# One weighted graph aggregation and three graph attention layers with layer normalisation

A Trainium2 kernel in raw Bass, and a series of changes to it. Each change is traced through the code, then its result is given.

Each of four layers has an edge phase over 25 chunks of 2048 edges and a node phase over 100 units of four node tiles. In the edge phase Pool gathers source rows by indirect DMA, ScalarE scales them into a four-slot `msg` ring, and PE multiplies `msg` by one-hot matrices that DVE builds in `hot`, so that sums form in two PSUM windows which DVE adds into `nodes`. A sum that runs over a chunk boundary is formed by PE in `carry_ps`, and DVE adds it to the first row of the next chunk. The node phase transposes, projects and normalises the units through `unit_loop`. Every engine runs its own instruction stream, and counting semaphores such as `hot_done`, `win_done`, `add_done`, `msg_done` and `gat_in` order the engines.

## The inputs

The reference program's inputs, by name, type and shape:

~~~text
x: float32 [50000, 64]
src: int32 [50000]
dst: int32 [50000]
edge_attr_32: float32 [50000, 32]
edge_weight: float32 [50000]
L0_gnn_W: float32 [64, 64]
L0_gnn_b: float32 [64]
L1_gnn_W_emb: float32 [32, 64]
L1_gnn_b_emb: float32 [64]
L1_gnn_Wl: float32 [3, 64, 64]
L1_gnn_bl: float32 [3, 64]
L1_gnn_Wr: float32 [3, 64, 64]
L1_gnn_br: float32 [3, 64]
L1_gnn_We: float32 [3, 64, 64]
L1_gnn_att: float32 [3, 64]
L1_gnn_bias: float32 [3, 64]
~~~

## The kernel

This version passes the check below. Parts that the changes do not touch are left out, as marked.

~~~python
from contextlib import ExitStack
import numpy as np
import concourse.bass as bass
from concourse import mybir
F32 = mybir.dt.float32
BF16 = mybir.dt.bfloat16
I32 = mybir.dt.int32
I16 = mybir.dt.int16
ALU = mybir.AluOpType
ACT = mybir.ActivationFunctionType
AX = mybir.AxisListType.X
ds = bass.ds
P = 128
N = 50000
E = 50000
C = 64
R = 32
GAT = 3
LAYERS = 1 + GAT
CH = 16
NCH = -(-E // (P * CH))
ET = NCH * CH
NT = ET
ROWS = ET * P
NTR = -(-N // P)
STEPS = 7
PAIRS = 2 * STEPS
ROUNDS = -(-(ET + NTR - 1) // PAIRS)
K = ROUNDS * PAIRS
W = 68
WGT, LAST, MAXI = C, C + 1, C + 2
SELP = 100
SELQ = ET // SELP
QUAD = 4
QCH = CH // QUAD
UNITS = NT // QUAD
BIG = 1e30
FAR = 1 << 17
SLOPE = 0.2
EPS = 1e-5
PROJ = 3 * C
def w(eng, sem, value):
    if not isinstance(value, int) or value > 0:
        eng.wait_ge(sem, value)
def waits_apart(eng, reached, *waits):
    known = [(sem, v if isinstance(v, int) else eng.to_reg(v)) for sem, v in waits]
    eng.wait_ge(reached, 1)
    for sem, v in known:
        if not isinstance(v, int) or v > 0:
            eng.wait_ge(sem, v)
def chunk_loop(eng, body, layer):
    peeled = 1 if layer == 0 else 0
    body(0, 0)
    for it in range(peeled):
        for k in range(1, 5):
            body(it, k)
    with eng.Fori(peeled, (NCH - 1) // 4) as it:
        for k in range(1, 5):
            body(it, k)
def unit_loop(eng, stages):
    def turn(four, r):
        for s, stage in enumerate(stages):
            if stage is None:
                continue
            if isinstance(four, int) and not 0 <= 4 * four + r - s < UNITS:
                continue
            stage(4 * four + (r - s), (r - s) % 4, four + (r - s) // 4 + 1)
    peeled = -(-(len(stages) - 1) // 4)
    for x in range(peeled):
        for r in range(4):
            turn(x, r)
    with eng.Fori(peeled, UNITS // 4) as it:
        for r in range(4):
            turn(it, r)
    for r in range(len(stages) - 1):
        turn(UNITS // 4, r)
def build(nc, io):
    ctx = ExitStack()
    with ctx:
        def sb(name, shape, dt=F32):
            return ctx.enter_context(nc.sbuf_tensor(name, shape, dt))
        def sem(name):
            return ctx.enter_context(nc.semaphore(name))
        def dram(name, shape, dt=F32):
            return nc.dram_tensor(name, shape, dt, kind="Internal").ap()
# ... lines 86 to 88 left out
        def unit_rows(tab, u):
            return tab.rearrange("(t p) c -> p t c", p=P)[:, ds(QUAD * u, QUAD), :]
# ... lines 91 to 137 left out
        def part(at, n, shape, rows=P):
            v = region[0:rows, at:at + n]
            names = " ".join("abcd"[:len(shape)])
            return v.rearrange(f"p ({names}) -> p {names}", **dict(zip("abcd", shape)))
# ... lines 142 to 149 left out
        bank = [ctx.enter_context(nc.psum_tensor(f"bank{i}", [P, 512], F32)) for i in range(8)]
# ... lines 151 to 179 left out
        HALF = E // 8
# ... lines 181 to 218 left out
        HK = K // 2
        N_LOADS = 28
# ... lines 221 to 279 left out
        EVEN = [(NCH + 1) // 2, NCH // 2]
        def gath_target(layer, it, k, q):
            kk = k + NCH * layer
            uses = 2 * it + kk // 2 + 1
            if layer == 0:
                return uses * 16 * QUAD
            return 16 * QUAD * EVEN[kk % 2] + (uses - EVEN[kk % 2]) * 32 * QUAD
        block = ctx.enter_context(nc.Block())
        @block.sync
        def _(sp):
            def load(to, frm):
                sp.dma_start(to, frm).then_inc(loads, 16)
            load(last_i, io["tile_last"])
            load(rows_i[:, 0], io["row_dst"].rearrange("(q p) l -> p q l", p=SELP))
# ... lines 294 to 314 left out
            def edge_phase(layer):
                def idx(it, k):
                    kk = k + NCH * layer
                    w(sp, msg_done, 4 * it + kk - 3)
                    sp.dma_start(edge_idx[:, kk % 4], io["edge_idx"][ds(4 * it + k, 1)].rearrange(
                        "o p a t -> (o p) a t")).then_inc(idx_in[kk % 4], 16)
                def body(it, k):
                    idx(it, k)
                    if layer == 0:
                        return
                    for q in range(QCH):
                        n = 4 * (4 * it + k + NCH * (layer - 1)) + q
                        w(sp, z_done, n - 3)
                        sp.dma_start(attr[:, q, :], io["attr_t"][:, ds((4 * it + k) * CH * P + q * 512, 512)]
                                     ).then_inc(attr_in[q], 16)
                if layer:
                    for s in range(4):
                        sp.wait_ge(row_out[s], PER_LAYER * layer)
                        sp.wait_ge(norm_out[s], PER_LAYER // 2)
                    sp.wait_ge(s_score, UNITS * layer)
                chunk_loop(sp, body, layer)
            def node_phase(layer):
                n0 = UNITS * layer
                cur = (layer - 1) % 2
                nxt = layer % 2
                def fetch(u, s, n):
                    if layer == 0:
                        w(sp, y_done, u - 3)
                        sp.dma_start(loaded[:, s], unit_rows(io["x"], u)).then_inc(row_in[s], 16)
                    else:
                        w(sp, self_part, UNITS * (layer - 1) + u - 3)
                        sp.dma_start(loaded[:, s], unit_rows(xl_tab[cur], u)).then_inc(row_in[s], 16)
                    if layer == GAT:
                        w(sp, res_added, 2 * (u - 3))
                        sp.dma_start(projected[:, s, :, 0:C], unit_rows(x1_tab, u)).then_inc(res_in[s], 16)
                def store_norm(u, s, n):
                    sp.wait_ge(norm_done, (0 if layer == 0 else UNITS) + u + 1)
                    to = x1_tab if layer == 0 else io["out"]
                    sp.dma_start(unit_rows(to, u), h[:, s]).then_inc(norm_out[s], 16)
                def store_proj(u, s, n):
                    sp.wait_ge(proj_copied, 2 * (n0 + u + 1))
                    sp.dma_start(unit_rows(xl_tab[nxt], u), projected[:, s, :, 0:C]).then_inc(row_out[s], 16)
                    sp.dma_start(unit_rows(xr_tab[nxt], u), projected[:, s, :, C:2 * C]).then_inc(row_out[s], 16)
                sp.wait_ge(add_done[1], ROUNDS * (layer + 1) + 1)
                if layer == 0:
                    unit_loop(sp, [fetch, None, None, store_norm, None, store_proj])
                elif layer < GAT:
                    unit_loop(sp, [fetch, None, store_proj])
                else:
                    unit_loop(sp, [fetch, None, None, store_norm])
            for layer in range(LAYERS):
                edge_phase(layer)
                node_phase(layer)
            for s in range(4):
                sp.wait_ge(norm_out[s], PER_LAYER)
        @block.gpsimd
        def _(pool):
            g = nc.gpsimd
            g.memset(ident[:, :], 0.0).then_inc(consts, 1)
            g.memset(zeros_b[:, :], 0.0).then_inc(consts, 1)
            g.memset(zero_row[:, :], 0.0).then_inc(consts, 1)
            g.memset(ones_b, 1.0).then_inc(consts, 1)
            g.memset(mean_c, 0.0).then_inc(consts, 1)
            g.iota(iota_i, pattern=[[1, P]], base=0, channel_multiplier=0).then_inc(consts, 1)
            g.iota(pid_i, pattern=[[0, 1]], base=0, channel_multiplier=1).then_inc(consts, 1)
            g.iota(tile_i, pattern=[[SELP, SELQ]], base=0, channel_multiplier=1).then_inc(consts, 1)
            g.iota(chunk_k, pattern=[[CH, NCH]], base=CH, channel_multiplier=0).then_inc(consts, 1)
            g.iota(round_i, pattern=[[0, NCH], [PAIRS, ROUNDS]], base=PAIRS,
                   channel_multiplier=0).then_inc(consts, 1)
            g.iota(k_i, pattern=[[1, K]], base=0, channel_multiplier=0).then_inc(consts, 1)
            pool.wait_ge(consts, 11)
            g.affine_select(out=ident[:, :], in_=ident[:, :], compare_op=ALU.not_equal, fill=1.0,
                            base=0, pattern=[[-1, P]], channel_multiplier=1).then_inc(consts, 1)
            pool.wait_ge(consts, 12)
            g.memset(mean_c[R:R + 1, C:C + 1], 1.0).then_inc(consts, 1)
            pool.wait_ge(prep_v, PV["all"])
            def edge_phase(layer):
                table = io["x"] if layer == 0 else xl_tab[(layer - 1) % 2]
                def body(it, k):
                    kk = k + NCH * layer
                    waits_apart(pool, consts, (idx_in[kk % 4], 16 * (it + kk // 4 + 1)),
                                (msg_done, 4 * it + kk - 1))
                    for t in range(CH):
                        q = (kk % 2) * QCH + t // QUAD
                        pool.indirect_dma_start(
                            gathered[:, kk % 2, t, :], None, table,
                            bass.IndirectOffsetOnAxis(edge_idx[:, kk % 4, 0, t:t + 1], 0),
                        ).then_inc(gat_in[q], 16)
                        if layer:
                            pool.indirect_dma_start(
                                gathered_r[:, kk % 2, t, :], None, xr_tab[(layer - 1) % 2],
                                bass.IndirectOffsetOnAxis(edge_idx[:, kk % 4, 1, t:t + 1], 0),
                            ).then_inc(gat_in[q], 16)
                if layer:
                    for s in range(4):
                        pool.wait_ge(row_out[s], PER_LAYER * layer)
                        pool.wait_ge(norm_out[s], PER_LAYER // 2)
                    pool.wait_ge(s_score, UNITS * layer)
                chunk_loop(pool, body, layer)
            def node_phase(layer):
                n0 = UNITS * (layer - 1)
                def clear(u, s, n):
                    if layer == 0:
                        pool.wait_ge(copy_done, u + 1)
                    else:
                        pool.wait_ge(edge_part, n0 + u + 1)
                    g.tensor_copy(nodes[:, ds(QUAD * u, QUAD), :],
                                  zero_row[:, None, :].to_broadcast([P, QUAD, W])).then_inc(cleared, 1)
                def self_share(u, s, n):
                    pool.wait_ge(row_in[s], 16 * ((UNITS // 4) * layer + n))
                    w(pool, h_done, n0 + u - 3)
                    g.tensor_tensor(t_self[:, s], loaded[:, s],
                                    c_self[:, ds(QUAD * u, QUAD)][:, :, None].to_broadcast([P, QUAD, C]),
                                    ALU.mult).then_inc(self_part, 1)
                if layer == 0:
                    unit_loop(pool, [None, clear, None, None, None, None])
                else:
                    pool.wait_ge(coef_v, 10 * layer)
                    unit_loop(pool, [self_share, clear if layer < GAT else None,
                                     None] + [None] * (layer == GAT))
            for layer in range(LAYERS):
# ... lines 436 to 438 left out
        def _(pe):
# ... lines 440 to 452 left out
            pe.wait_ge(prep_v, PV["fold"])
            mm(bank[4][0:R, 0:1], fold, attr_sum, start=True, stop=True)
            for n in range(GAT):
                last = mm(bank[5][0:R + 1, n * C:(n + 1) * C], emb_t, we_in[:, n, :], start=True, stop=True)
            last.then_inc(prep_t, 1)
            pe.wait_ge(prep_v, PV["we"])
            for n in range(GAT):
                last = mm(bank[6][0:C + 1, n * C:(n + 1) * C], mean_c, we[:, n, :], start=True, stop=True)
            last.then_inc(prep_t, 1)
            def rounds(layer, c):
                lo = pe.value_load(round_tab[0:1, ds(c, 1)], min_val=0, max_val=ROUNDS)
                hi = pe.value_load(round_tab[0:1, ds(c + 1, 1)], min_val=0, max_val=ROUNDS)
                with pe.Fori(lo, hi) as r:
                    g = r + (ROUNDS * layer + 1)
                    for b in range(2):
                        _, ring = nc.values_load_multi_w_load_instructions(
                            pair_tab[0:1, ds(r, 1), b, 0:STEPS].rearrange("p a b -> p (a b)"),
                            engines=(PE,), min_val=0, max_val=4 * CH - 1)
                        _, off = nc.values_load_multi_w_load_instructions(
                            pair_tab[0:1, ds(r, 1), 2 + b, 0:STEPS].rearrange("p a b -> p (a b)"),
                            engines=(PE,), min_val=0, max_val=STEPS - 1)
                        pe.wait_ge(add_done[b], g)
                        mm(win_ps[b][:, 0:STEPS * W], zeros_b[:, 0:P], zeros_b[:, 0:STEPS * W],
                           start=True, stop=True, skip_group_check=True)
                        pe.wait_ge(hot_done[b], g + 1)
                        for s in range(STEPS):
                            last = mm(win_ps[b][:, ds(off[s] * W, W)], hot[b][:, s, :],
                                      msg[:, ds(ring[s], 1), :].rearrange("p o w -> p (o w)"),
                                      start=False, stop=True, skip_group_check=True)
                        last.then_inc(win_done[b], 1)
            def carry(layer, it, k):
                kk = k + NCH * layer
                n = 4 * it + kk
                if isinstance(it, int) and k == 0:
                    pe.wait_ge(msg_done, n + 1)
                w(pe, carried, 4 * it + k + (NCH - 1) * layer)
                pe.wait_ge(cross_done, n + 1)
                for t in range(CH):
                    last = mm(carry_ps[0:1, 0:W], cross_ring[:, kk % 2, t:t + 1],
                              msg[:, (k % 4) * CH + t, :], start=t == 0, stop=t == CH - 1)
                last.then_inc(carry_done, 1)
            def edge_phase(layer):
                def scores(it, k):
                    kk = k + NCH * layer
                    n1 = 4 * it + k + NCH * (layer - 1)
                    for q in range(QCH):
                        nq = 4 * n1 + q
                        slot = kk % 2 * QCH + q
                        pe.wait_ge(gat_in[slot], gath_target(layer, it, k, q))
                        pe.wait_ge(attr_in[q], 16 * (n1 + 1))
                        w(pe, leaky_done, nq - 1)
                        z = z_ps[q % 2]
                        rows = slice(q * QUAD, (q + 1) * QUAD)
                        mm(z[:, 0:QUAD * C], ident[:, :], gathered[:, kk % 2, rows, :].rearrange("p a b -> p (a b)"),
                           start=True, stop=True, skip_group_check=True)
                        mm(z[:, 0:QUAD * C], ident[:, :], gathered_r[:, kk % 2, rows, :].rearrange("p a b -> p (a b)"),
                           start=False, stop=True, skip_group_check=True)
                        for t in range(QUAD):
                            last = mm(z[:, t * C:(t + 1) * C], attr[:, q, t * P:(t + 1) * P],
                                      we[:, layer - 1, :], start=False, stop=t == QUAD - 1,
                                      skip_group_check=True)
                        last.then_inc(z_done, 1)
                    waits_apart(pe, consts, (score_done, QCH * (n1 + 1)))
                    tr(tr_ps[0:CH, 0:P], score[:, kk % 2, :], ident[:, :]).then_inc(score_t, 1)
                    waits_apart(pe, consts, (scans, 2 * (n1 + 1)))
                    tr(row_ps[0:1, 0:CH], scan_f[:, P - 1:P], ident[0:CH, 0:CH])
                    tr(row_ps[0:1, CH:2 * CH], scan_b[:, 0:1], ident[0:CH, 0:CH]).then_inc(ends_t, 1)
                    waits_apart(pe, consts, (rows_done, 3 * (n1 + 1)))
                    tr(row_ps[0:CH, 32:33], fwd_row[:, kk % 2, 0:CH], ident[0:1, 0:1])
                    tr(row_ps[0:CH, 33:34], bwd_row[:, 1:CH + 1], ident[0:1, 0:1]).then_inc(rows_t, 1)
                    waits_apart(pe, consts, (max_done, n1 + 1))
                    tr(row_ps[:, 64:64 + CH], seg_max[:, :], ident[0:CH, 0:CH]).then_inc(max_t, 1)
                def body(it, k):
                    if layer:
                        scores(it, k)
                    if not (isinstance(it, int) and k == 0):
                        rounds(layer, 4 * it + k - 1)
                    carry(layer, it, k)
                if layer:
                    pe.wait_ge(proj_copied, 2 * UNITS * layer)
                chunk_loop(pe, body, layer)
                rounds(layer, NCH - 1)
            def node_phase(layer):
                n0 = UNITS * layer
                def f_transpose(u, s, n):
                    waits_apart(pe, consts, (copy_done, u + 1), (f_t_copied, u - 1), (h_t_copied, u - 3))
                    for t in range(QUAD):
                        last = tr(ht_ps[s % 2][0:C, t * P:(t + 1) * P], h[:, s, t, :], ident[:, :])
                    last.then_inc(f_t, 1)
                def y(u, s, n):
                    pe.wait_ge(f_t_copied, u + 1)
                    pe.wait_ge(row_in[s], 16 * n)
                    w(pe, center_done, u - 1)
                    mm(y_ps[s % 2][:, 0:QUAD * C], ident[:, :], loaded[:, s].rearrange("p a b -> p (a b)"),
                       start=True, stop=True, skip_group_check=True)
                    for t in range(QUAD):
                        last = mm(y_ps[s % 2][:, t * C:(t + 1) * C], h_t[:, s, t * P:(t + 1) * P], w0[:, :],
                                  start=False, stop=True, skip_group_check=True)
                    last.then_inc(y_done, 1)
                def h_transpose(u, s, n):
                    if layer == 0:
                        other = min(u + 3, UNITS) if isinstance(u, int) else u + 3
                        waits_apart(pe, consts, (norm_done, u + 1), (f_t_copied, other), (h_t_copied, u - 1))
                    else:
                        waits_apart(pe, consts, (h_done, n0 - UNITS + u + 1), (h_t_copied, n0 + u - 1))
                    for t in range(QUAD):
                        last = tr(ht_ps[s % 2][0:C, t * P:(t + 1) * P], h[:, s, t, :], ident[:, :])
                    last.then_inc(h_t_done, 1)
                def project(u, s, n):
                    pe.wait_ge(h_t_copied, n0 + u + 1)
                    w(pe, proj_copied, 2 * (n0 + u - 1))
                    for t in range(QUAD):
                        last = mm(pj_ps[2 * (s % 2) + t // 2][:, t % 2 * PROJ:(t % 2 + 1) * PROJ],
                                  h_t[:, s, t * P:(t + 1) * P], pw[:, layer, :],
                                  start=t % 2 == 0, stop=t % 2 == 1, skip_group_check=True)
                    last.then_inc(proj_done, 1)
                pe.wait_ge(add_done[1], ROUNDS * (layer + 1) + 1)
                if layer == 0:
                    unit_loop(pe, [f_transpose, y, None, h_transpose, project, None])
                elif layer < GAT:
                    unit_loop(pe, [h_transpose, project, None])
            for layer in range(LAYERS):
                edge_phase(layer)
                node_phase(layer)
        @block.scalar
        def _(act):
            a = nc.scalar.activation
            act.wait_ge(prep_v, PV["all"])
            def edge_phase(layer):
                def body(it, k):
                    kk = k + NCH * layer
                    n = 4 * it + kk
                    n1 = n - NCH
                    ring = (k % 4) * CH
                    if layer:
                        for q in range(QCH):
                            nq = 4 * n1 + q
                            act.wait_ge(z_done, nq + 1)
                            w(act, leaky_done, nq - 1)
                            a(relu_z[:, q % 2], z_ps[q % 2][:, 0:QUAD * C].rearrange("p (t c) -> p t c", t=QUAD),
                              ACT.Relu, scale=1.0 - SLOPE).then_inc(relu_done, 1)
                        act.wait_ge(arg_done, n1 + 1)
                        w(act, carried, 4 * it + k - 1 + (NCH - 1) * layer)
                        a(rescale[:, :], neg_arg[:, :], ACT.Exp, scale=-1.0).then_inc(rescale_done, 1)
                        act.wait_ge(less_done, n1 + 1)
                        w(act, carry_done, n - 1)
                        a(msg[:, ring:ring + CH, WGT], less_max[:, :], ACT.Exp).then_inc(exp_done, 1)
                        act.wait_ge(exp_done, n1 + 1)
                        for t in range(CH):
                            last = a(msg[:, ring + t, 0:C], gathered[:, kk % 2, t, :], ACT.Copy,
                                     scale=msg[:, ring + t, WGT:WGT + 1])
                    else:
                        w(act, carry_done, n - 1)
                        for t in range(CH):
                            if t % QUAD == 0:
                                act.wait_ge(gat_in[kk % 2 * QCH + t // QUAD],
                                            gath_target(0, it, k, t // QUAD))
                            last = a(msg[:, ring + t, 0:C], gathered[:, kk % 2, t, :], ACT.Copy,
                                     scale=weight[:, ds((4 * it + k) * CH + t, 1)])
                    last.then_inc(msg_done, 1)
                if layer:
                    act.wait_ge(win_done[1], ROUNDS * layer + 1)
                chunk_loop(act, body, layer)
            def node_phase(layer):
                n0 = UNITS * layer
                ln0 = 0 if layer == 0 else UNITS
                def copy_sums(u, s, n):
                    w(act, h_t_done, u - 3)
                    w(act, norm_out[s], 16 * (n - 1))
                    a(h[:, s], nodes[:, ds(QUAD * u, QUAD), 0:C], ACT.Copy).then_inc(copy_done, 1)
                def f_copy(u, s, n):
                    act.wait_ge(f_t, u + 1)
                    w(act, proj_done, u - 3)
                    a(h_t[0:C, s, :], ht_ps[s % 2][0:C, :], ACT.Copy).then_inc(f_t_copied, 1)
                def square(u, s, n):
                    act.wait_ge(center_done, ln0 + u + 1)
                    w(act, var_done, ln0 + u - 1)
                    a(leaky[:, s % 2], h[:, s], ACT.Square).then_inc(square_done, 1)
                    act.wait_ge(var_done, ln0 + u + 1)
                    a(stat[:, s, 2], stat[:, s, 1], ACT.Sqrt, bias=eps_c[:, 0:1], scale=1.0 / C).then_inc(dev_done, 1)
                def h_copy(u, s, n):
                    act.wait_ge(h_t_done, n0 + u + 1)
                    w(act, proj_done, n0 + u - 3)
                    if layer:
                        a(h_t[0:C, s, :], ht_ps[s % 2][0:C, :], ACT.Relu,
                          bias=bias_c[:, layer - 1:layer]).then_inc(h_t_copied, 1)
                    else:
                        act.wait_ge(y_done, u + 1)
                        a(h_t[0:C, s, :], ht_ps[s % 2][0:C, :], ACT.Copy).then_inc(h_t_copied, 1)
                def proj_copy(u, s, n):
                    act.wait_ge(proj_done, n0 + u + 1)
                    w(act, s_leaky, n0 + u - 3)
                    w(act, row_out[s], PER_LAYER * layer + 32 * (n - 1))
                    for b in range(2):
                        a(projected[:, s, 2 * b:2 * b + 2, :],
                          pj_ps[2 * (s % 2) + b][:, 0:2 * PROJ].rearrange("p (t c) -> p t c", t=2),
                          ACT.Copy).then_inc(proj_copied, 1)
                if layer:
                    act.wait_ge(coef_v, 10 * (layer - 1) + 4)
                    a(c_edge[:, :], c_edge[:, :], ACT.Exp).then_inc(coef_a, 1)
                    a(c_self[:, :], c_self[:, :], ACT.Exp).then_inc(coef_a, 1)
                else:
                    act.wait_ge(add_done[1], ROUNDS + 1)
                    act.wait_ge(msg_done, NCH)
                if layer == 0:
                    unit_loop(act, [copy_sums, f_copy, square, h_copy, proj_copy, None])
                elif layer < GAT:
                    unit_loop(act, [h_copy, proj_copy, None])
                else:
                    unit_loop(act, [None, square, None, None])
            for layer in range(LAYERS):
                edge_phase(layer)
                node_phase(layer)
        @block.vector
        def _(dve):
            v = nc.vector
            step = [0]
            def seq(ins):
                step[0] += 1
                ins.then_inc(prep_v, 1)
                dve.wait_ge(prep_v, step[0])
            dve.wait_ge(loads, 16 * N_LOADS)
            dve.wait_ge(consts, 13)
            seq(v.tensor_copy(iota_f[:, :], iota_i))
            seq(v.tensor_copy(part_id[:, :], pid_i))
# ... lines 678 to 749 left out
            seq(v.tensor_tensor(ccol[:, 1], cols_i[:, 2], cols_i[:, 3], ALU.is_equal))
            seq(v.tensor_tensor(crosses[:, :], ccol[:, 0], ccol[:, 1], ALU.mult))
            dve.wait_ge(prep_t, 4)
            seq(v.tensor_tensor(pw[:, :, 2 * C:], pw[:, :, 0:C], pw[:, :, C:2 * C], ALU.add))
            seq(v.tensor_tensor(pw[:, :, 2 * C:], pw[:, :, 2 * C:],
                                bank[6][0:C + 1, 0:GAT * C].rearrange("p (a b) -> p a b", a=GAT), ALU.add))
            seq(v.memset(h_t[C:C + 1, :, :], 1.0))
            seq(v.memset(bwd_row[:, :], -BIG))
            seq(v.memset(eps_c[:, :], EPS))
            for s in (*hot_done, *win_done, *add_done):
                v.memset(less_max[:, 0:1], 0.0).then_inc(s, 1)
                dve.wait_ge(s, 1)
            seq(v.memset(spare, 0.0))
            seq(v.memset(scratch, 0.0))
            assert step[0] == PV["all"], step
            def rounds(layer, c):
                lo = dve.value_load(round_tab[0:1, ds(c, 1)], min_val=0, max_val=ROUNDS)
                hi = dve.value_load(round_tab[0:1, ds(c + 1, 1)], min_val=0, max_val=ROUNDS)
                with dve.Fori(lo, hi) as r:
                    g = r + (ROUNDS * layer + 1)
                    _, first = nc.values_load_multi_w_load_instructions(
                        tile_tab[0:1, ds(r, 1), 0:2].rearrange("p a b -> p (a b)"),
                        engines=(DVE,), min_val=0, max_val=NTR - 1)
                    for b in range(2):
                        dve.wait_ge(win_done[b], g)
                        dve.wait_ge(hot_done[b], g)
                        v.tensor_tensor(hot[b][:, :, :], iota_f[:, None, :].to_broadcast([P, STEPS, P]),
                                        dst_rel[:, ds(r * PAIRS + b * STEPS, STEPS)][:, :, None].to_broadcast([P, STEPS, P]),
                                        ALU.is_equal).then_inc(hot_done[b], 1)
                    for b in range(2):
                        dve.wait_ge(win_done[b], g + 1)
                        dve.wait_ge(add_done[1 - b], g + b)
                        table = nodes[:, ds(first[b], STEPS), :]
                        v.tensor_tensor(table, table,
                                        win_ps[b][:, 0:STEPS * W].rearrange("p (t w) -> p t w", t=STEPS),
                                        ALU.add).then_inc(add_done[b], 1)
            def edge_phase(layer):
                def scores(it, k):
# ... lines 788 to 846 left out
                    top = row_ps[:, 64:64 + CH]
                    v.tensor_tensor(less_max[:, :], score[:, kk % 2, :], top, ALU.subtract).then_inc(less_done, 1)
                    w(dve, carry_done, 4 * it + kk - 1)
                    ring = (k % 4) * CH
                    flag = last_edge[:, ds(c * CH, CH)]
                    v.tensor_copy(msg[:, ring:ring + CH, LAST], flag).then_inc(flags_done, 1)
                    v.tensor_tensor(msg[:, ring:ring + CH, MAXI], flag, top, ALU.mult).then_inc(flags_done, 1)
                def body(it, k):
                    kk = k + NCH * layer
                    n = 4 * it + kk
                    c = 4 * it + k
                    first = isinstance(it, int) and k == 0
                    if layer:
                        scores(it, k)
                    w(dve, carry_done, n - 1)
                    v.tensor_copy(cross_ring[:, kk % 2, :], crosses[:, ds(c * CH, CH)]).then_inc(cross_done, 1)
                    if not first:
                        rounds(layer, c - 1)
                        dve.wait_ge(msg_done, n + 1)
                        dve.wait_ge(carry_done, n)
                        if layer:
                            dve.wait_ge(rescale_done, n - NCH + 1)
                        ring = (k % 4) * CH
                        v.scalar_tensor_tensor(out=msg[0:1, ring, 0:C + 1], in0=carry_ps[0:1, 0:C + 1],
                                               scalar=rescale[:, 0:1] if layer else 1.0,
                                               in1=msg[0:1, ring, 0:C + 1], op0=ALU.mult,
                                               op1=ALU.add).then_inc(carried, 1)
                if layer:
                    dve.wait_ge(cleared, UNITS * layer)
                chunk_loop(dve, body, layer)
                rounds(layer, NCH - 1)
            def node_phase(layer):
                n0 = UNITS * layer
                nn = UNITS * (layer - 1)
                ln0 = 0 if layer == 0 else UNITS
                def coefficients():
                    base = [10 * (layer - 1)]
                    def cs(ins):
                        base[0] += 1
                        ins.then_inc(coef_v, 1)
                        dve.wait_ge(coef_v, base[0])
                    t1 = hot[0][:, :, :].rearrange("p a b -> p (a b)")[:, 0:NT]
                    t2 = hot[1][:, :, :].rearrange("p a b -> p (a b)")[:, 0:NT]
                    dve.wait_ge(add_done[0], ROUNDS * (layer + 1) + 1)
                    dve.wait_ge(add_done[1], ROUNDS * (layer + 1) + 1)
                    cs(v.tensor_scalar(t1, nodes[:, :, LAST], BIG, BIG, ALU.mult, ALU.subtract))
                    cs(v.tensor_tensor(t1, t1, nodes[:, :, MAXI], ALU.add))
                    cs(v.tensor_tensor(t2, t1, self_score[:, :], ALU.max))
                    v.tensor_tensor(c_edge[:, :], t1, t2, ALU.subtract)
                    cs(v.tensor_tensor(c_self[:, :], self_score[:, :], t2, ALU.subtract))
                    dve.wait_ge(coef_a, 2 * layer)
                    cs(v.tensor_tensor(t1, c_edge[:, :], nodes[:, :, WGT], ALU.mult))
                    cs(v.tensor_tensor(t1, t1, c_self[:, :], ALU.add))
                    cs(v.tensor_scalar(t1, t1, 1e-16, None, ALU.add))
# ... lines 901 to 903 left out
                def new_rows(u, s, n):
                    if layer < GAT:
                        w(dve, h_t_done, n0 + u - 3)
                    else:
                        w(dve, norm_out[s], PER_LAYER // 2 + 16 * (n - 1))
                    q = ds(QUAD * u, QUAD)
                    v.tensor_tensor(h[:, s], nodes[:, q, 0:C],
                                    c_edge[:, q][:, :, None].to_broadcast([P, QUAD, C]),
                                    ALU.mult).then_inc(edge_part, 1)
                    dve.wait_ge(edge_part, nn + u + 1)
                    dve.wait_ge(self_part, nn + u + 1)
                    v.tensor_tensor(h[:, s], h[:, s], t_self[:, s], ALU.add).then_inc(h_done, 1)
                def norm_center(u, s, y):
                    w(dve, norm_done, ln0 + u - 3)
                    v.tensor_reduce(stat[:, s, 0], y, AX, ALU.add).then_inc(mean_sum, 1)
                    dve.wait_ge(mean_sum, ln0 + u + 1)
                    v.tensor_scalar(stat[:, s, 3], stat[:, s, 0], -1.0 / C, None, ALU.mult).then_inc(mean_done, 1)
                    dve.wait_ge(mean_done, ln0 + u + 1)
                    v.tensor_tensor(h[:, s], y, stat[:, s, 3][:, :, None].to_broadcast([P, QUAD, C]),
                                    ALU.add).then_inc(center_done, 1)
                def center0(u, s, n):
                    dve.wait_ge(y_done, u + 1)
                    dve.wait_ge(f_t, u + 1)
                    norm_center(u, s, y_ps[s % 2][:, 0:QUAD * C].rearrange("p (t c) -> p t c", t=QUAD))
                def center3(u, s, n):
                    dve.wait_ge(h_done, nn + u + 1)
                    v.tensor_tensor(h[:, s], h[:, s], bias_b[:, None, :].to_broadcast([P, QUAD, C]),
                                    ALU.add).then_inc(res_added, 1)
                    dve.wait_ge(res_added, 2 * u + 1)
                    dve.wait_ge(res_in[s], 16 * n)
                    v.tensor_tensor(h[:, s], h[:, s], projected[:, s, :, 0:C], ALU.add).then_inc(res_added, 1)
                    dve.wait_ge(res_added, 2 * u + 2)
                    norm_center(u, s, h[:, s])
                def scale(u, s, n):
                    dve.wait_ge(square_done, ln0 + u + 1)
                    v.tensor_reduce(stat[:, s, 1], leaky[:, s % 2], AX, ALU.add).then_inc(var_done, 1)
                    dve.wait_ge(dev_done, ln0 + u + 1)
                    v.reciprocal(stat[:, s, 3], stat[:, s, 2]).then_inc(inv_done, 1)
                    dve.wait_ge(inv_done, ln0 + u + 1)
                    v.tensor_tensor(h[:, s], h[:, s], stat[:, s, 3][:, :, None].to_broadcast([P, QUAD, C]),
                                    ALU.mult).then_inc(norm_done, 1)
# ... lines 945 to 969 left out
PER_LAYER = 32 * (UNITS // 4)
PE = mybir.EngineType.PE
DVE = mybir.EngineType.DVE
PV = {"before": 12, "pick": 23, "fold": 31, "we": 33, "all": 71}
def kernel(**inputs):
# ... lines 975 to 978 left out
    def padded(v, fill):
        return np.pad(v, [(0, pad)] + [(0, 0)] * (v.ndim - 1), constant_values=fill)
    def columns(v):
        return np.ascontiguousarray(v.reshape(ET, P).T)
# ... lines 983 to 1008 left out
    io = {k: nc.dram_tensor(f"in_{k}", v.shape, mybir.dt.from_np(v.dtype), kind="ExternalInput").ap()
          for k, v in ins.items()}
    io["out"] = nc.dram_tensor("out_x", (ROWS, C), F32, kind="ExternalOutput").ap()
# ... lines 1012 to 1015 left out
~~~

## The check

Each version is built for the chip and then run in the instruction-level simulator with its race detector on. The run must end, and the outputs must be finite and agree with the reference within bounds. A version can fail by a data race (a PSUM bank conflict among them), a semaphore race, a deadlock, NaN or inf, wrong values, a read of memory that it has not written, or a refusal by the build. The simulator fills memory that was never written with NaN and refuses most reads of bytes that still belong to an earlier tile.

## Change 1, to the kernel above

~~~diff
--- before.py
+++ after.py
@@ -463,7 +463,7 @@
                 lo = pe.value_load(round_tab[0:1, ds(c, 1)], min_val=0, max_val=ROUNDS)
                 hi = pe.value_load(round_tab[0:1, ds(c + 1, 1)], min_val=0, max_val=ROUNDS)
                 with pe.Fori(lo, hi) as r:
-                    g = r + (ROUNDS * layer + 1)
+                    g = r + ROUNDS * layer
                     for b in range(2):
                         _, ring = nc.values_load_multi_w_load_instructions(
                             pair_tab[0:1, ds(r, 1), b, 0:STEPS].rearrange("p a b -> p (a b)"),
@@ -485,7 +485,7 @@
                 n = 4 * it + kk
                 if isinstance(it, int) and k == 0:
                     pe.wait_ge(msg_done, n + 1)
-                w(pe, carried, 4 * it + k + (NCH - 1) * layer)
+                pe.wait_ge(carried, 4 * it + k + (NCH - 1) * layer)
                 pe.wait_ge(cross_done, n + 1)
                 for t in range(CH):
                     last = mm(carry_ps[0:1, 0:W], cross_ring[:, kk % 2, t:t + 1],
~~~

The change lowers the round count `g` in PE's `rounds` by one and makes `carry` wait on `carried` directly, without the `w` guard. Two things are to be checked: whether PE's waits on `add_done[b]` and `hot_done[b]` still cover the add and the one-hot build that each round needs, and whether the wait on `carried` is valid when its value is zero.

In prep, `v.memset(less_max[:, 0:1], 0.0).then_inc(s, 1)` raises every `hot_done`, `win_done` and `add_done` to 1. DVE's `rounds` keeps `g = r + (ROUNDS * layer + 1)`, so in layer 0 its build for round r takes `hot_done[b]` from r + 1 to r + 2. PE now waits for `g + 1`, which is r + 1.

In round 0 that is 1, and the prep memset alone supplies it. PE's last other tie to DVE is `cross_done` in `carry`, and DVE issues that copy before the build. PE's matmuls therefore read `hot[0][:, s, :]` with nothing ordering them after DVE's `is_equal` write. The wait on `add_done[b]` is also one short: in round 1 the zeroing matmul can overwrite `win_ps[0]` before round 0's add has read it. That fault comes second, because round 0 has no earlier add.

`carried` rises once per chunk after the first. For chunk 0 of layer 0 the unguarded wait asks for 0, which any count meets, so that edit is harmless. The unsynchronised read of `hot[0]` is a data race.

Verdict: it fails with a data race.

Result: the version failed with a data race.

~~~text
RaceCondition: Single-core race (core 0)
READ(hot0) without proper synchronization with prior op WRITE(hot0) which is DVE instruction #80, but this READ is only synchronized with DVE instructions through #78.
Prior Instruction I-20162 : DVE TensorTensor out=[dt.float32@hot0_set:[[896, 128], [1, 896]]] in=[dt.float32@iota_f_set:[[128, 128], [0, 7], [1, 128]], dt.float32@dst_rel_set:R[DVE_tmp_20167][[798, 128], [1, 7], [0, 128]]] op=AluOpType.is_equal  update:S[hot_done0]++1
Current Instruction I-3987 :  PE Matmult out=[dt.float32@bank4_set:R[PE_tmp_3985][[512, 128], [1, 68]]] in=[dt.float32@msg_set:R[PE_tmp_3979][[4352, 128], [1, 68]], dt.float32@hot0_set:[[896, 128], [1, 128]]] start_tensor_calc=False stop_tensor_calc=True tile_size=(128, 128) tile_position=(0, 0) 
~~~

## Change 2, to the kernel above

~~~diff
--- before.py
+++ after.py
@@ -48,8 +48,7 @@
     for sem, v in known:
         if not isinstance(v, int) or v > 0:
             eng.wait_ge(sem, v)
-def chunk_loop(eng, body, layer):
-    peeled = 1 if layer == 0 else 0
+def chunk_loop(eng, body, peeled=0):
     body(0, 0)
     for it in range(peeled):
         for k in range(1, 5):
@@ -332,7 +331,7 @@
                         sp.wait_ge(row_out[s], PER_LAYER * layer)
                         sp.wait_ge(norm_out[s], PER_LAYER // 2)
                     sp.wait_ge(s_score, UNITS * layer)
-                chunk_loop(sp, body, layer)
+                chunk_loop(sp, body, peeled=1 if layer == 0 else 0)
             def node_phase(layer):
                 n0 = UNITS * layer
                 cur = (layer - 1) % 2
@@ -355,7 +354,7 @@
                     sp.wait_ge(proj_copied, 2 * (n0 + u + 1))
                     sp.dma_start(unit_rows(xl_tab[nxt], u), projected[:, s, :, 0:C]).then_inc(row_out[s], 16)
                     sp.dma_start(unit_rows(xr_tab[nxt], u), projected[:, s, :, C:2 * C]).then_inc(row_out[s], 16)
-                sp.wait_ge(add_done[1], ROUNDS * (layer + 1) + 1)
+                sp.wait_ge(add_done[1], ROUNDS * (layer + 1))
                 if layer == 0:
                     unit_loop(sp, [fetch, None, None, store_norm, None, store_proj])
                 elif layer < GAT:
@@ -463,7 +462,7 @@
                 lo = pe.value_load(round_tab[0:1, ds(c, 1)], min_val=0, max_val=ROUNDS)
                 hi = pe.value_load(round_tab[0:1, ds(c + 1, 1)], min_val=0, max_val=ROUNDS)
                 with pe.Fori(lo, hi) as r:
-                    g = r + (ROUNDS * layer + 1)
+                    g = r + ROUNDS * layer
                     for b in range(2):
                         _, ring = nc.values_load_multi_w_load_instructions(
                             pair_tab[0:1, ds(r, 1), b, 0:STEPS].rearrange("p a b -> p (a b)"),
@@ -485,7 +484,7 @@
                 n = 4 * it + kk
                 if isinstance(it, int) and k == 0:
                     pe.wait_ge(msg_done, n + 1)
-                w(pe, carried, 4 * it + k + (NCH - 1) * layer)
+                pe.wait_ge(carried, 4 * it + k + (NCH - 1) * layer)
                 pe.wait_ge(cross_done, n + 1)
                 for t in range(CH):
                     last = mm(carry_ps[0:1, 0:W], cross_ring[:, kk % 2, t:t + 1],
@@ -530,7 +529,7 @@
                     carry(layer, it, k)
                 if layer:
                     pe.wait_ge(proj_copied, 2 * UNITS * layer)
-                chunk_loop(pe, body, layer)
+                chunk_loop(pe, body)
                 rounds(layer, NCH - 1)
             def node_phase(layer):
                 n0 = UNITS * layer
@@ -566,7 +565,7 @@
                                   h_t[:, s, t * P:(t + 1) * P], pw[:, layer, :],
                                   start=t % 2 == 0, stop=t % 2 == 1, skip_group_check=True)
                     last.then_inc(proj_done, 1)
-                pe.wait_ge(add_done[1], ROUNDS * (layer + 1) + 1)
+                pe.wait_ge(add_done[1], ROUNDS * (layer + 1))
                 if layer == 0:
                     unit_loop(pe, [f_transpose, y, None, h_transpose, project, None])
                 elif layer < GAT:
@@ -611,8 +610,8 @@
                                      scale=weight[:, ds((4 * it + k) * CH + t, 1)])
                     last.then_inc(msg_done, 1)
                 if layer:
-                    act.wait_ge(win_done[1], ROUNDS * layer + 1)
-                chunk_loop(act, body, layer)
+                    act.wait_ge(win_done[1], ROUNDS * layer)
+                chunk_loop(act, body)
             def node_phase(layer):
                 n0 = UNITS * layer
                 ln0 = 0 if layer == 0 else UNITS
@@ -652,7 +651,7 @@
                     a(c_edge[:, :], c_edge[:, :], ACT.Exp).then_inc(coef_a, 1)
                     a(c_self[:, :], c_self[:, :], ACT.Exp).then_inc(coef_a, 1)
                 else:
-                    act.wait_ge(add_done[1], ROUNDS + 1)
+                    act.wait_ge(add_done[1], ROUNDS)
                     act.wait_ge(msg_done, NCH)
                 if layer == 0:
                     unit_loop(act, [copy_sums, f_copy, square, h_copy, proj_copy, None])
@@ -756,9 +755,6 @@
             seq(v.memset(h_t[C:C + 1, :, :], 1.0))
             seq(v.memset(bwd_row[:, :], -BIG))
             seq(v.memset(eps_c[:, :], EPS))
-            for s in (*hot_done, *win_done, *add_done):
-                v.memset(less_max[:, 0:1], 0.0).then_inc(s, 1)
-                dve.wait_ge(s, 1)
             seq(v.memset(spare, 0.0))
             seq(v.memset(scratch, 0.0))
             assert step[0] == PV["all"], step
@@ -766,7 +762,7 @@
                 lo = dve.value_load(round_tab[0:1, ds(c, 1)], min_val=0, max_val=ROUNDS)
                 hi = dve.value_load(round_tab[0:1, ds(c + 1, 1)], min_val=0, max_val=ROUNDS)
                 with dve.Fori(lo, hi) as r:
-                    g = r + (ROUNDS * layer + 1)
+                    g = r + ROUNDS * layer
                     _, first = nc.values_load_multi_w_load_instructions(
                         tile_tab[0:1, ds(r, 1), 0:2].rearrange("p a b -> p (a b)"),
                         engines=(DVE,), min_val=0, max_val=NTR - 1)
@@ -873,7 +869,7 @@
                                                op1=ALU.add).then_inc(carried, 1)
                 if layer:
                     dve.wait_ge(cleared, UNITS * layer)
-                chunk_loop(dve, body, layer)
+                chunk_loop(dve, body)
                 rounds(layer, NCH - 1)
             def node_phase(layer):
                 n0 = UNITS * layer
@@ -887,8 +883,8 @@
                         dve.wait_ge(coef_v, base[0])
                     t1 = hot[0][:, :, :].rearrange("p a b -> p (a b)")[:, 0:NT]
                     t2 = hot[1][:, :, :].rearrange("p a b -> p (a b)")[:, 0:NT]
-                    dve.wait_ge(add_done[0], ROUNDS * (layer + 1) + 1)
-                    dve.wait_ge(add_done[1], ROUNDS * (layer + 1) + 1)
+                    dve.wait_ge(add_done[0], ROUNDS * (layer + 1))
+                    dve.wait_ge(add_done[1], ROUNDS * (layer + 1))
                     cs(v.tensor_scalar(t1, nodes[:, :, LAST], BIG, BIG, ALU.mult, ALU.subtract))
                     cs(v.tensor_tensor(t1, t1, nodes[:, :, MAXI], ALU.add))
                     cs(v.tensor_tensor(t2, t1, self_score[:, :], ALU.max))
~~~

The change drops the initial increments of `hot_done`, `win_done` and `add_done`, lowers waits on them by one, and turns `chunk_loop`'s third argument into a peel count. Two things are to be checked: whether each wait on these semaphores names the same round as before, and whether each `chunk_loop` call, including Pool's with `layer`, runs every chunk once with valid wait values.

Without the prep loop, `hot_done[b]` and `add_done[b]` count DVE's rounds and `win_done[b]` counts PE's, all from 0. With `g = r + ROUNDS * layer` on both engines, DVE rebuilds `hot[b]` after g finished PE rounds, PE zeroes `win_ps[b]` after g adds, and each waits for `g + 1` to use the other's current result. Round 0's waits for 0 have no earlier round to cover, and PE has by then passed `cross_done` for chunk 0, which follows DVE's prep. Each layer adds 57, and the printed phase waits name `ROUNDS * (layer + 1)`, `ROUNDS * layer` or `ROUNDS`. The removed memsets did not use `seq`, so `step[0]` still equals `PV["all"]`, and the subtract in `scores` writes all of `less_max`.

`chunk_loop` runs 1 + 4 × `peeled` + 4 × (6 − `peeled`) = 25 chunks, also with Pool's 0 to 3. In an unpeeled layer 0 the lowest register values are 0 for `carry_done` and Pool's `msg_done`, and 1 for `carried`. SP's `4 * it + kk - 3` would start at −2, but SP still peels that turn, and `w` drops non-positive integers.

Verdict: it passes the check.

Result: the version passed the check.

## Change 3, on top of change 2

This one passes the check and is taken as given; later changes start from it.

~~~diff
--- before.py
+++ after.py
@@ -409,7 +409,7 @@
                         pool.wait_ge(row_out[s], PER_LAYER * layer)
                         pool.wait_ge(norm_out[s], PER_LAYER // 2)
                     pool.wait_ge(s_score, UNITS * layer)
-                chunk_loop(pool, body, layer)
+                chunk_loop(pool, body)
             def node_phase(layer):
                 n0 = UNITS * (layer - 1)
                 def clear(u, s, n):
~~~

## Change 4, on top of change 3

~~~diff
--- before.py
+++ after.py
@@ -529,7 +529,7 @@
                     carry(layer, it, k)
                 if layer:
                     pe.wait_ge(proj_copied, 2 * UNITS * layer)
-                chunk_loop(pe, body)
+                chunk_loop(pe, body, layer)
                 rounds(layer, NCH - 1)
             def node_phase(layer):
                 n0 = UNITS * layer
~~~

The change passes `layer` as the peel count of PE's `chunk_loop`, so PE unrolls that many turns before its hardware loop in each layer. Two things are to be checked: whether `scores`, `rounds` and `carry` wait on the same values and take the same branches when `it` is a Python integer, and whether the added copies of `rounds` fit PE's registers.

In layer L, PE now runs `body(0, 0)`, 4L copies with an integer `it`, and `Fori(L, 6)`: 1 + 4L + 4(6 − L) = 25 chunks in order. The peeled copies have `k` from 1 to 4, so `isinstance(it, int) and k == 0` is still true only for `body(0, 0)`, and each copy calls `rounds`. Slots depend on `k`, `kk` and `q`. The wait formulas give the same numbers: for layer 1, `it` = 0 and `k` = 1, `gat_in` needs 13 × 64 + 128 = 960, `attr_in` 32 and `carried` 25. There `nq - 1` is at least 3, so the integer guards in `w` and `waits_apart` drop none of the peeled waits.

A copy of `rounds` uses `lo`, `hi`, `r`, `g` and, per window, seven `ring` and seven `off` values, and none is used after that copy. The peeled copies stand one after another outside the outer `Fori`, as four did in layer 0 of the first kernel, and no `it` register is live there. The four copies inside that loop need the same values plus `it`, so the peak demand on PE's registers does not rise.

Verdict: it passes the check.

Result: the version passed the check.
